# Gated cross-attention layers with a top-2 expert feed-forward and a dense feed-forward

A Trainium2 kernel in raw Bass, and a series of changes to it. Each change is traced through the code, then its result is given.

The kernel keeps `X`, 2048 rows in 16 tiles, in SBUF and passes it through gated attention, a feed-forward of 16 experts with two chosen per row, a layer that uses the mean context, and a dense feed-forward. For the experts, the tensor engine counts assignments with matmuls, and the vector engine turns the counts into row positions `pos`, one-hot tables `ohr` and `ohb` and the weight offsets `eoff`; matmuls over the two tables give the gather list, which the vector engine copies into `perm`. Then 48 blocks of 128 rows go through `blocks`, in which the tensor, scalar and vector engines hand each block on through semaphores such as `b_tx`, `b_xh` and `b_xl`. Each engine runs its own instruction stream. Order within an engine comes mostly from `Chain`, whose `done` waits for that engine's own completions, and order between engines comes from explicit `wait_ge` lines.

## The inputs

The reference program's inputs, by name, type and shape:

~~~text
x: float32 [2, 1024, 256]
ctx_1024: float32 [2, 64, 256]
g_xattn: float32 [2]
g_ffn: float32 [2]
L0_xattn_Wq: float32 [256, 256]
L0_xattn_bq: float32 [256]
L0_xattn_Wk: float32 [256, 256]
L0_xattn_bk: float32 [256]
L0_xattn_Wv: float32 [256, 256]
L0_xattn_bv: float32 [256]
L0_ffn_gate_w: float32 [256, 16]
L0_ffn_w1: float32 [16, 256, 128]
L0_ffn_w3: float32 [16, 256, 128]
L0_ffn_w2: float32 [16, 128, 256]
L1_xattn_W: float32 [256, 512]
L1_xattn_b: float32 [256]
L1_ffn_w1_w: float32 [1024, 256]
L1_ffn_w1_s: float32 [1024]
L1_ffn_w2_w: float32 [1024, 256]
L1_ffn_w2_s: float32 [1024]
L1_ffn_h1_w: float32 [1024, 1024]
L1_ffn_h1_s: float32 [1024]
L1_ffn_h2_w: float32 [1024, 1024]
L1_ffn_h2_s: float32 [1024]
L1_ffn_w3_w: float32 [256, 1024]
L1_ffn_w3_s: float32 [256]
~~~

## The kernel

This version passes the check below. Parts that the changes do not touch are left out, as marked.

~~~python
from contextlib import ExitStack
import concourse.bass as bass
from concourse import mybir
F32 = mybir.dt.float32
F32R = mybir.dt.float32r
I32 = mybir.dt.int32
U32 = mybir.dt.uint32
F16 = mybir.dt.float16
ALU = mybir.AluOpType
ACT = mybir.ActivationFunctionType
AX = mybir.AxisListType
P = 128
D = 256
DK = D // P
T = 2048
NT = T // P
TG = 4
GN = TG * P
NG = NT // TG
NB = 2
KEYS = 64
E = 16
H = 128
TOPK = 2
F = 1024
FK = F // P
PANEL = 512
NPAN = FK + 2 * 2 * FK + DK * FK * P // PANEL
EXP_COLS = DK * 2 * H + D
EPS = 1e-5
NBLK = T * TOPK // P + E
LATE = 16
C_BQ, C_BK, C_S1, C_S2, C_H1, C_H2, C_N = 0, 2, 4, 12, 20, 28, 36
R_BV, R_B1, R_S3, R_G, R_N = 0, 256, 512, 768, 772
K_TRI, K_R = 0, P
K_B = K_R + P
K_E = K_B + NBLK
K_TOK = K_E + E
K_SEG = K_TOK + NT
K_N = K_SEG + E * NT
class Chain:
    def __init__(self, eng, sem):
        self.eng, self.sem, self.n = eng, sem, 0
    def __call__(self, ins):
        self.n += 1
        ins.then_inc(self.sem, 1)
    def done(self):
        self.eng.wait_ge(self.sem, self.n)
    def restart(self):
        self.done()
        self.eng.sem_clear(self.sem)
        self.n = 0
def flamingo_kernel(nc, x, ctxT, cols, rows, wq, wkT, wvT, gate, experts, w1T, w2T, panels, consts, identity, out):
    with ExitStack() as ctx:
        at = [nc.sbuf_base + (-nc.sbuf_base) % 32]
        def place(name, shape, dt=F32, offset=None):
            size = 4
            for n in shape[1:]:
                size *= n
            if offset is None:
                offset = at[0]
                at[0] += size + -size % 32
            return nc.alloc_sbuf_tensor_at(name, shape, dt, offset=offset), offset + size
        def psum(name):
            return ctx.enter_context(nc.psum_tensor(name, [P, 512], F32))
        def sem(name):
            return ctx.enter_context(nc.semaphore(name))
# ... lines 68 to 74 left out
        X, _ = place("X", [P, NT, D])
# ... lines 76 to 87 left out
        W1l, _ = place("W1l", [P, DK, D], F32R)
        ident, _ = place("ident", [P, P])
        colv, _ = place("colv", [P, C_N])
        tg, _ = place("tg", [P, 4])
        w3s, _ = place("w3s", [P, D])
        crow, _ = place("crow", [P, NB, D])
        stats, _ = place("stats", [P, TG, 6])
        LN = 4
        mv, _ = place("mv", [P, LN, TG, 2])
        veps, _ = place("veps", [P, LN, TG])
        nmean, _ = place("nmean", [P, LN, TG])
        rstd, _ = place("rstd", [P, LN, TG])
        nmr, _ = place("nmr", [P, LN, TG])
        mhalf, _ = place("mhalf", [P, TG])
        ones, _ = place("ones", [1, P])
        unused, _ = place("unused", [1, 1])
        wtop, _ = place("wtop", [P, NT, TOPK])
        slots, _ = place("slots", [P, TOPK, NT], U32)
        perm, _ = place("perm", [P, NBLK], U32)
        eoff, _ = place("eoff", [1, NBLK + 6], I32)
        diff, _ = place("diff", [P, NPAN])
        flagf, _ = place("flagf", [P, 2])
        flag, _ = place("flag", [P, 1], I32)
        assert at[0] <= nc.sbuf_usable_end, (at[0], nc.sbuf_usable_end)
        def over(start, end):
            top = [start]
            def put(name, shape, dt=F32):
                size = 2 if dt == F16 else 4
                for n in shape[1:]:
                    size *= n
                offset = top[0]
                top[0] += size + -size % 32
                assert top[0] <= end, (name, top[0], end)
                return nc.alloc_sbuf_tensor_at(name, shape, dt, offset=offset)
            return put
        e_off = w_end - 4 * LATE * PANEL
        put = over(e_off, b_end)
        EH, EL = put("EH", [P, E * EXP_COLS], F32R), put("EL", [P, E * EXP_COLS], F32R)
# ... lines 126 to 137 left out
        QK = put("QK", [P, DK, P])
        qkrow = put("qkrow", [1, NB, TG, KEYS])
        V = put("V", [KEYS, NB, D])
        csum = put("csum", [P, DK * NB])
        xb = put("xb", [P, NG, TG, D])
        NES = 4
        ES = put("ES", [P, NES, EXP_COLS])
# ... lines 145 to 155 left out
        lt = put("lt", [P, NT, E])
        eq = put("eq", [P, TOPK, E, NT])
        both = put("both", [P, E, NT])
        m8 = put("m8", [P, NT, 8])
        ix8 = put("ix8", [P, NT, 8], U32)
        ixf = put("ixf", [P, NT, TOPK])
        mxr, rden, wsum = (put(n, [P, NT]) for n in ("mxr", "rden", "wsum"))
        kr16, kb16 = put("kr16", [P, P], F16), put("kb16", [P, NBLK], F16)
        prow, pblk = put("prow", [P, TOPK * NT], F16), put("pblk", [P, TOPK * NT], F16)
        put = over(row_off, xa_off)
        blk_eq = put("blk_eq", [1, NBLK, E])
        put = over(xa_off, xa_off + 8 * TG * D)
        inc, pos = put("inc", [P, E, NT]), put("pos", [P, E, NT])
        picked = put("picked", [P, TOPK, E, NT])
        cnt, cmod, padded, pinc, pbase = (put(n, [P, E]) for n in ("cnt", "cmod", "padded", "pinc", "pbase"))
        posf = put("posf", [P, TOPK * NT])
        cnti, prowi = put("cnti", [P, E], U32), put("prowi", [P, TOPK * NT], U32)
        ohb = put("ohb", [P, TOPK, NT, NBLK], F16)
        esum = put("esum", [1, NBLK])
        put = over(xt_off, sg_off)
        ohr = put("ohr", [P, TOPK * NT, P], F16)
        kc = nc.alloc_sbuf_tensor_at("kc", [P, K_N], F32, offset=wlo_off)
        STAGES = 4
# ... lines 179 to 220 left out
        xb_dram = nc.dram_tensor("xb_dram", (T, D), F32, kind="Internal").ap()
        ys_dram = nc.dram_tensor("ys_dram", (NBLK * P, D), F32, kind="Internal").ap()
        SETUP_LOADS = 11
        BODY = 8
        def blocks(eng, turn, last, before=None):
            first, count = 4, (NPAN - LATE - 4) // BODY
            for i in range(-1, first):
                if before and i == 0:
                    before(i, i)
                turn(i, i)
            with eng.Fori(0, count) as j:
                if before:
                    before(BODY * j + first, first)
                for c in range(first, first + BODY):
                    turn(BODY * j + c, c)
            for i in range(first + BODY * count, last + 1):
                if before and (i - first) % BODY == 0:
                    before(i, i)
                turn(i, i)
        def panel_stage(c):
            c %= STAGES
            return stage[:, c, :] if c < 2 else stage2[:, c - 2, :]
        def panel_place(w):
            if w < NPAN - LATE:
                return Wr[:, w * PANEL:(w + 1) * PANEL]
            return Wlo[:, w % 2, :]
        def hold(eng, i):
            if not isinstance(i, int):
                eng.sem_inc(held, 1)
        def tiles(g):
            return lambda j: X[:, bass.ds(g * TG + j, 1), :].rearrange("p a d -> p (a d)")
        def group(g):
            return X[:, bass.ds(g * TG, TG), :]
        @block.sync
        def _(eng):
            def load_expert(e):
                if e >= NES:
                    eng.wait_ge(pool_el, e - NES + 1)
                eng.dma_start(ES[:, e % NES, :], experts[e]).then_inc(dma_exp[e % NES], 16)
# ... lines 260 to 277 left out
            def sp_block(i, c):
                whole = isinstance(i, int)
                if c == -1:
                    eng.wait_ge(dve_perm, 1)
                    for b in range(2, STAGES):
                        eng.dma_start(panel_stage(b), panels[b]).then_inc(dma_pan[b], 16)
# ... lines 284 to 289 left out
            def ys_blocks(i):
                return ys_dram.rearrange("(b p) d -> b p d", p=P)[i]
# ... lines 292 to 298 left out
            def store_result(g):
                eng.wait_ge(f_out, g + 1)
                eng.dma_start(out_tiles[:, g * TG:(g + 1) * TG, :], outb[:, :, :]).then_inc(f_dma, 16)
# ... lines 302 to 316 left out
        def _(eng):
# ... lines 318 to 326 left out
            def factors(which, g):
                eng.wait_ge(ln_var[which], g + 1)
                if not (isinstance(g, int) and g == 0):
                    eng.wait_ge(ln_done[which], TG * g)
                eng.tensor_tensor(rstd[:, which, :], veps[:, which, :], mhalf[:, :], ALU.pow).then_inc(ln_rstd[which], 1)
                eng.wait_ge(ln_rstd[which], 2 * g + 1)
                eng.tensor_tensor(nmr[:, which, :], nmean[:, which, :], rstd[:, which, :],
                                  ALU.mult).then_inc(ln_rstd[which], 1)
            done = [0]
            def split_low(n):
                for e in range(done[0], min(E, done[0] + n)):
                    eng.wait_ge(act_eh, e + 1)
                    eng.tensor_tensor(EL[:, e * EXP_COLS:(e + 1) * EXP_COLS], ES[:, e % NES, :],
                                      EH[:, e * EXP_COLS:(e + 1) * EXP_COLS].bitcast(F32),
                                      ALU.subtract).then_inc(pool_el, 1)
                done[0] += n
            factors(0, 0)
            for k in range(NG + 2):
# ... lines 345 to 349 left out
                split_low(1)
            eng.wait_ge(dve_perm, 1)
            eng.wait_ge(dma_xb, 16 * NG)
            for i in range(NBLK):
# ... lines 354 to 367 left out
            def add_row(g):
                eng.wait_ge(ln_done[2], TG * (g + 1))
                b = g // (NG // NB)
                eng.tensor_tensor(group(g), group(g), crow[:, b:b + 1, :].to_broadcast([P, TG, D]),
                                  ALU.add).then_inc(n_row, 1)
# ... lines 373 to 381 left out
            def late_panels(first, last):
                for w in range(first, last):
                    eng.wait_ge(dma_pan[w % 2], 16 * (NPAN // STAGES + w // 2 + 1))
                    eng.tensor_copy(Wr[:, (NPAN - LATE + w) * PANEL:(NPAN - LATE + w + 1) * PANEL],
                                    stage[:, w % 2, :]).then_inc(pool_late, 1)
# ... lines 387 to 393 left out
            def low_panels(g, first, last):
                with eng.Fori(first // 2, last // 2) as j:
                    for b in range(2):
                        eng.wait_ge(dma_pan[b], (g * (NPAN // 2) + j) * 16 + (NPAN // STAGES + LATE // 2 + 1) * 16)
                        eng.wait_ge(lo_used, g * NPAN + 2 * j + (b + 1))
                        eng.tensor_tensor(Wlo[:, b, :], stage[:, b, :],
                                          Wr[:, bass.ds((2 * j + b) * PANEL, PANEL)].bitcast(F32),
                                          ALU.subtract).then_inc(lo_ready, 1)
            def add_residual(g):
                eng.wait_ge(f_w3r, 2 * g + 3)
                eng.tensor_tensor(outb[:, :, :], outb[:, :, :], group(g), ALU.add).then_inc(f_out, 1)
            def front(g):
                gather_rows(g)
                factors(2, g)
                add_row(g)
# ... lines 409 to 422 left out
            with eng.Else():
                for g in range(NG):
# ... lines 425 to 427 left out
                    add_residual(g)
        def statistics(eng, own, src, which, g, make=None):
            for j in range(TG):
                if make:
# ... lines 432 to 441 left out
            own.done()
            eng.tensor_scalar(veps[:, which, :], mv[:, which, :, 1], EPS, None, ALU.add).then_inc(ln_var[which], 1)
        def normalise(eng, src, dst, which, g):
            eng.wait_ge(ln_rstd[which], 2 * g + 2)
            hold(eng, g)
            for j in range(TG):
                ins = eng.activation(dst(j), src(j), ACT.Identity, bias=nmr[:, which, j:j + 1],
                                     scale=rstd[:, which, j:j + 1])
                ins.then_inc(ln_done[which], 1)
        @block.vector
        def _(eng):
# ... lines 453 to 466 left out
            own.done()
            eng.memset(eoff[:, :], 0).then_inc(dve_setup, 1)
            def rest_of_setup():
                eng.wait_ge(pe_setup, 4)
# ... lines 471 to 473 left out
                own(eng.tensor_scalar(crow[:, :, :], bank[3][:, :].rearrange("p (b d) -> p b d", b=NB), tg[:, 1:2],
                                      None, ALU.mult))
                own.done()
                eng.memset(diff[:, :], 0.0).then_inc(dve_setup, 1)
                own(eng.tensor_copy(W1h[:, :, :], W1s[:, :, :]))
                own.done()
                own(eng.tensor_tensor(W1l[:, :, :], W1s[:, :, :], W1h[:, :, :].bitcast(F32), ALU.subtract))
            def scores_shifted(g):
                eng.wait_ge(pe_s, g + 1)
                sc = bank[2][:, 0:TG * KEYS].rearrange("p (t n) -> p t n", t=TG)
                own(eng.reduce_max(mx[:, :], sc, AX.X))
                own.done()
                eng.tensor_tensor(pr[:, g % 2, :, :], sc, mx[:, :].unsqueeze(2).to_broadcast([P, TG, KEYS]),
                                  ALU.subtract).then_inc(dve_s, 1)
            def weights_sum(g):
                eng.wait_ge(act_p, g + 1)
                own(eng.reduce_sum(den[:, :], pr[:, g % 2, :, :], AX.X))
                own.done()
                own(eng.reciprocal(den[:, :], den[:, :]))
                own.done()
                own(eng.tensor_scalar(coef[:, :], den[:, :], tg[:, 0:1], None, ALU.mult))
                own.done()
            def attended(g):
                def make(j):
                    eng.wait_ge(pe_o, 2 * g + j // 2 + 1)
                    own(eng.scalar_tensor_tensor(tiles(g)(j), bank[4 + j // 2][:, (j % 2) * D:(j % 2 + 1) * D],
                                                 coef[:, j:j + 1], tiles(g)(j), ALU.mult, ALU.add))
                statistics(eng, own, tiles(g), 1, g, make)
            def residual(g):
                eng.wait_ge(ln_done[1], TG * (g + 1))
                own(eng.scalar_tensor_tensor(group(g), xb[:, g, :, :], tg[:, 2:3], group(g), ALU.mult, ALU.add))
            c_r, c_b = kc[:, K_R:K_R + P], kc[:, K_B:K_B + NBLK]
            c_e, c_tok, c_seg = kc[:, K_E:K_E + E], kc[:, K_TOK:K_TOK + NT], kc[:, K_SEG:K_SEG + E * NT]
            def logits_shifted(g):
                eng.wait_ge(pe_lg, g + 1)
                lg = bank[6 + g % 2][:, 0:TG * E].rearrange("p (t e) -> p t e", t=TG)
                ts = slice(g * TG, (g + 1) * TG)
                own(eng.reduce_max(mxr[:, ts], lg, AX.X))
                own.done()
                eng.tensor_tensor(lt[:, ts, :], lg, mxr[:, ts].unsqueeze(2).to_broadcast([P, TG, E]),
                                  ALU.subtract).then_inc(dve_lt, 1)
            def two_largest(g):
                eng.wait_ge(act_lt, g + 1)
                ts = slice(g * TG, (g + 1) * TG)
                own(eng.reduce_sum(rden[:, ts], lt[:, ts, :], AX.X))
                own.done()
                own(eng.reciprocal(rden[:, ts], rden[:, ts]))
                own.done()
                own(eng.tensor_tensor(lt[:, ts, :], lt[:, ts, :], rden[:, ts].unsqueeze(2).to_broadcast([P, TG, E]),
                                      ALU.mult))
                own.done()
# ... lines 525 to 529 left out
                own.done()
                own(eng.tensor_copy(ixf[:, ts, :], ix8[:, ts, 0:TOPK]))
                own.done()
                for r in range(TOPK):
                    own(eng.tensor_tensor(eq[:, r, :, ts], c_e.unsqueeze(2).to_broadcast([P, E, TG]),
                                          ixf[:, ts, r].unsqueeze(1).to_broadcast([P, E, TG]), ALU.is_equal))
                own.done()
                eng.tensor_tensor(both[:, :, ts], eq[:, 0, :, ts], eq[:, 1, :, ts], ALU.add).then_inc(dve_both, 1)
            for k in range(NG + 3):
# ... lines 539 to 552 left out
                    residual(k - 2)
                if k == 3:
                    own(eng.tensor_copy(kr16[:, :], c_r))
                    own(eng.tensor_copy(kb16[:, :], c_b))
                if k >= 3:
                    two_largest(k - 3)
            own(eng.tensor_tensor(wsum[:, :], m8[:, :, 0], m8[:, :, 1], ALU.add))
            own.done()
            own(eng.reciprocal(wsum[:, :], wsum[:, :]))
            own.done()
            own(eng.tensor_scalar(wsum[:, :], wsum[:, :], tg[:, 2:3], None, ALU.mult))
            own.done()
            own(eng.tensor_tensor(wtop[:, :, :], m8[:, :, 0:TOPK], wsum[:, :].unsqueeze(2).to_broadcast([P, NT, TOPK]),
                                  ALU.mult))
            rank = bank[0][:, 0:E * NT].rearrange("p (e t) -> p e t", e=E)
            eng.wait_ge(pe_rank, 1)
            own(eng.tensor_tensor_scan(inc[:, :, :].rearrange("p e t -> p (e t)"), c_seg, bank[1][:, 0:E * NT], 0.0,
                                       ALU.mult, ALU.add))
            own.done()
            own(eng.tensor_scalar(cnt[:, :], inc[:, :, NT - 1], float(P - 1), None, ALU.add))
            own.done()
            own(eng.tensor_copy(cnti[:, :], cnt[:, :]))
            own.done()
            own(eng.tensor_scalar(cnti[:, :], cnti[:, :], P - 1, None, ALU.bitwise_and))
            own.done()
            own(eng.tensor_copy(cmod[:, :], cnti[:, :]))
            own.done()
            own(eng.tensor_tensor(padded[:, :], cnt[:, :], cmod[:, :], ALU.subtract))
            own.done()
            own(eng.tensor_tensor_scan(pinc[:, :], kc[:, K_SEG + 1:K_SEG + 2].to_broadcast([P, E]), padded[:, :], 0.0, ALU.mult, ALU.add))
            own(eng.tensor_tensor(pos[:, :, :], rank, inc[:, :, :], ALU.add))
            own.done()
            own(eng.tensor_tensor(pbase[:, :], pinc[:, :], padded[:, :], ALU.subtract))
            own.done()
            own(eng.tensor_tensor(pos[:, :, :], pos[:, :, :], pbase[:, :].unsqueeze(2).to_broadcast([P, E, NT]), ALU.add))
            own.done()
            for r in range(TOPK):
                own(eng.tensor_tensor(picked[:, r, :, :], eq[:, r, :, :], pos[:, :, :], ALU.mult))
            own.done()
            for r in range(TOPK):
                own(eng.reduce_sum(posf[:, r * NT:(r + 1) * NT], picked[:, r, :, :].rearrange("p e t -> p t e"), AX.X))
            own.done()
            own(eng.tensor_copy(slots[:, :, :].rearrange("p r t -> p (r t)"), posf[:, :]))
            own.done()
            own(eng.tensor_scalar(prowi[:, :], slots[:, :, :].rearrange("p r t -> p (r t)"), P - 1, None,
                                  ALU.bitwise_and))
            own.done()
            own(eng.tensor_copy(prow[:, :], prowi[:, :]))
            own.done()
            own(eng.tensor_tensor(pblk[:, :], posf[:, :], prow[:, :], ALU.subtract))
            own.done()
            for r in range(TOPK):
                ns = slice(r * NT, (r + 1) * NT)
                own(eng.tensor_tensor(ohr[:, ns, :], kr16[:, :].unsqueeze(1).to_broadcast([P, NT, P]),
                                      prow[:, ns].unsqueeze(2).to_broadcast([P, NT, P]), ALU.is_equal))
                own(eng.tensor_tensor(ohb[:, r, :, :], kb16[:, :].unsqueeze(1).to_broadcast([P, NT, NBLK]),
                                      pblk[:, ns].unsqueeze(2).to_broadcast([P, NT, NBLK]), ALU.is_equal))
                own.done()
                ins = eng.tensor_tensor(ohb[:, r, :, :], ohb[:, r, :, :],
                                        c_tok.unsqueeze(2).to_broadcast([P, NT, NBLK]), ALU.mult)
                ins.then_inc(dve_oh, 1)
            eng.wait_ge(pe_perm, 1)
            eng.tensor_copy(perm[:, :], bank[2][:, 0:NBLK]).then_inc(dve_perm, 1)
            own(eng.tensor_tensor(blk_eq[:, :, :], pinc[0:1, :].unsqueeze(1).to_broadcast([1, NBLK, E]),
                                  c_b[0:1, :].unsqueeze(2).to_broadcast([1, NBLK, E]), ALU.is_le))
            own.done()
            own(eng.reduce_sum(esum[:, :], blk_eq[:, :, :], AX.X))
            own.done()
            own(eng.tensor_scalar(esum[:, :], esum[:, :], float(E - 1), float(EXP_COLS), ALU.min, ALU.mult))
            own.done()
            eng.tensor_copy(eoff[:, 2:2 + NBLK], esum[:, :]).then_inc(dve_perm, 1)
            def low_x(i, b):
                eng.wait_ge(b_xh, i + 1)
                eng.tensor_tensor(bxl[:, b, :, :], bank[b][:, 0:DK * P].rearrange("p (k n) -> p k n", k=DK),
                                  bxh[:, b, :, :].bitcast(F32), ALU.subtract).then_inc(b_xl, 1)
            def product(i, b):
                eng.wait_ge(b_si, i + 1)
                eng.tensor_tensor(bh[:, b, :], bank[2 + b][:, H:2 * H], bsg[:, b, :], ALU.mult).then_inc(b_h, 1)
            def low_h(i, b):
                eng.wait_ge(b_hh, i + 1)
                eng.tensor_tensor(bhl[:, b, :], bank[4 + b][:, 0:P], bhh[:, b, :].bitcast(F32),
                                  ALU.subtract).then_inc(b_hl, 1)
            def check_panel(w, c, rounded):
                eng.wait_ge(act_pan, w + 1)
                eng.scalar_tensor_tensor(panel_stage(c), panel_stage(c), 1.0, rounded.bitcast(F32), ALU.mult,
                                         ALU.not_equal, accum_out=diff[:, bass.ds(w, 1)]).then_inc(dve_pan, 1)
            def dve_block(i, c):
                whole = isinstance(i, int)
                if not whole or i + 1 < NBLK:
                    low_x(i + 1, (c + 1) % 2)
                if not whole:
                    check_panel(i - 1, c - 1, Wr[:, bass.ds((i - 1) * PANEL, PANEL)])
                elif i - 1 in range(NPAN):
                    check_panel(i - 1, c - 1, panel_place(i - 1))
                if not whole or 0 <= i < NBLK:
                    product(i, c % 2)
                if not whole or 1 <= i <= NBLK:
                    low_h(i - 1, (c - 1) % 2)
            eng.wait_ge(dve_perm, 2)
            blocks(eng, dve_block, NBLK + 1)
            own(eng.reduce_max(flagf[:, 0:1], diff[:, :], AX.X))
            own.done()
            eng.tensor_scalar(flagf[:, 0:1], flagf[:, 0:1], 1.0, None, ALU.min).then_inc(dve_flag, 1)
            own.restart()
            def x2(g):
                def make(j):
                    eng.wait_ge(dma_yg[j], 16 * TOPK * g + 16 * TOPK)
                    for r, src in enumerate((xn, y2)):
                        if r:
                            own.done()
                        w = wtop[:, bass.ds(g * TG + j, 1), r:r + 1].rearrange("p a b -> p (a b)")
                        own(eng.scalar_tensor_tensor(tiles(g)(j), src[:, j, :], w, tiles(g)(j), ALU.mult, ALU.add))
                statistics(eng, own, tiles(g), 2, g, make)
            def low3(g):
                for k in range(DK):
                    eng.wait_ge(n_h3, DK * g + k + 1)
                    ins = eng.tensor_tensor(xTl[:, k, :], bank[6 + k][:, :], xTh[:, k, :].bitcast(F32), ALU.subtract)
                    if k < DK - 1:
                        own(ins)
                ins.then_inc(n_l3, 1)
            def x3(g):
                def make(j):
                    if j % 2 == 0:
                        eng.wait_ge(n_row, g + 1)
                        eng.wait_ge(n_p1, 2 * g + j // 2 + 1)
                        rows_ = X[:, bass.ds(g * TG + j, 2), :].rearrange("p a d -> p (a d)")
                        own(eng.scalar_tensor_tensor(rows_, bank[6 + j // 2][:, :], tg[:, 1:2], rows_, ALU.mult, ALU.add))
                statistics(eng, own, tiles(g), 3, g, make)
            def low4(g):
                for k in range(DK):
                    eng.wait_ge(n_h4, DK * g + k + 1)
                    ins = eng.tensor_tensor(xTl[:, k, :], bank[6 + k][:, :], xTh[:, k, :].bitcast(F32), ALU.subtract)
                    if k < DK - 1:
                        own(ins)
                ins.then_inc(n_l4, 1)
            def ffn(g, more):
                g3 = 3 * g
                for m in range(FK + 1):
# ... lines 691 to 694 left out
                    if m > 0:
                        eng.wait_ge(f_hh[m - 1], g + 1)
                        eng.tensor_tensor(hA[1][:, m - 1, :], sg[:, (m - 1) % 3, :], hA[0][:, m - 1, :].bitcast(F32),
                                          ALU.subtract).then_inc(f_hl[m - 1], 1)
                for layer, h in ((1, hB), (2, hA)):
                    for m in range(FK):
# ... lines 701 to 706 left out
                        eng.tensor_tensor(h[1][:, m, :], sg[:, r, :], h[0][:, m, :].bitcast(F32),
                                          ALU.subtract).then_inc(f_hl[m], 1)
                        if more and layer == 1 and m == 1:
                            x2(g + 1)
# ... lines 711 to 716 left out
                for q in range(2):
                    eng.wait_ge(f_w3[q], g + 1)
                    ins = eng.tensor_tensor(outb[:, 2 * q:2 * q + 2, :], bank[4 + q][:, :].rearrange("p (t d) -> p t d", t=2),
                                            w3s[:, :].unsqueeze(1).to_broadcast([P, 2, D]), ALU.mult)
                    ins.then_inc(f_w3r, 1)
                own.restart()
# ... lines 723 to 731 left out
        def _(eng):
            own = Chain(eng, act_own)
            def norm(src, dst, which, g):
                normalise(eng, src, dst, which, g)
            done = [0]
            def split_high(n):
                for e in range(done[0], min(E, done[0] + n)):
                    eng.wait_ge(dma_exp[e % NES], 16 * (e // NES + 1))
                    eng.activation(EH[:, e * EXP_COLS:(e + 1) * EXP_COLS], ES[:, e % NES, :],
                                   ACT.Copy).then_inc(act_eh, 1)
                done[0] += n
# ... lines 743 to 747 left out
            def empty(dst, b, ready, n, done_sem):
                eng.wait_ge(ready, n)
                for k in range(DK):
                    ins = eng.activation(dst[:, k, :], bank[b + k][:, :], ACT.Copy)
                    ins.then_inc(done_sem, 1)
# ... lines 753 to 777 left out
            def high_x(i, b):
                eng.wait_ge(b_tx, i + 1)
                eng.activation(bxh[:, b, :, :].rearrange("p k n -> p (k n)"), bank[b][:, 0:DK * P],
                               ACT.Copy).then_inc(b_xh, 1)
            def silu(i, b):
                eng.wait_ge(b_gu, i + 1)
                eng.activation(bsg[:, b, :], bank[2 + b][:, 0:H], ACT.Silu).then_inc(b_si, 1)
            def high_h(i, b):
                eng.wait_ge(b_th, i + 1)
                eng.activation(bhh[:, b, :], bank[4 + b][:, 0:P], ACT.Copy).then_inc(b_hh, 1)
            def rows_out(i, b, c4):
                eng.wait_ge(b_y, i + 1)
                eng.wait_ge(dma_ys[c4 % 4], 16 * (i // 4) + 16 if isinstance(i, int) else 4 * (i - c4) + 16 * (c4 // 4) + 16)
                eng.activation(yb[:, c4 % 4, :], bank[6 + b][:, 0:D], ACT.Copy).then_inc(b_ye, 1)
            def round_panel(w, c):
                eng.wait_ge(dma_pan[c % STAGES], 16 * (w // STAGES) + 16 if isinstance(w, int)
                            else 4 * (w - c) + 16 * (c // STAGES) + 16)
                dst = panel_place(w) if isinstance(w, int) else Wr[:, bass.ds(w * PANEL, PANEL)]
                if isinstance(w, int) and w >= NPAN - LATE + 2:
                    eng.wait_ge(dve_pan, w - 1)
                hold(eng, w)
                eng.activation(dst, panel_stage(c), ACT.Copy).then_inc(act_pan, 1)
            def act_block(i, c):
                whole = isinstance(i, int)
                if not whole or i + 1 < NBLK:
                    high_x(i + 1, (c + 1) % 2)
                if not whole or i in range(NPAN):
                    round_panel(i, c)
                if not whole or 0 <= i < NBLK:
                    silu(i, c % 2)
                if not whole or 1 <= i <= NBLK:
                    high_h(i - 1, (c - 1) % 2)
                if not whole or 2 <= i <= NBLK + 1:
                    rows_out(i - 2, c % 2, c - 2)
            eng.activation(unused[:, :], ones[:, 0:1], ACT.Silu)
            blocks(eng, act_block, NBLK + 1)
            def norm3(g):
                norm(tiles(g), lambda j: xn[:, j, :], 2, g)
            def norm4(g):
                norm(tiles(g), lambda j: xn[:, j, :], 3, g)
            def high(g, ready, done_sem):
                eng.wait_ge(ready, g + 1)
                for k in range(DK):
                    eng.activation(xTh[:, k, :], bank[6 + k][:, :], ACT.Copy).then_inc(done_sem, 1)
            def ffn(g, more):
                g3 = 3 * g
                for m in range(FK + 1):
                    if m < FK:
                        eng.wait_ge(f_pe[m], g3 + 1)
                        if m < 3:
                            eng.wait_ge(f_hl[m + 5], g3 + 1)
                        else:
                            eng.wait_ge(f_hl[m - 3], g3 + 1 + 1)
                        eng.activation(sg[:, m % 3, :], bank[2 * (m % 2)][:, :], ACT.Silu,
                                       scale=colv[:, C_S1 + m:C_S1 + m + 1]).then_inc(f_act[m], 1)
                    if m > 0:
# ... lines 834 to 860 left out
        def _(eng):
            mm = eng.matmul
            def three(dst, lhs, rhs, first, last):
                mm(dst, lhs[0], rhs[1], start=first, stop=False)
                mm(dst, lhs[1], rhs[0], start=False, stop=False)
                return mm(dst, lhs[0], rhs[0], start=False, stop=last)
# ... lines 867 to 880 left out
            def rest_of_setup():
                for b in range(NB):
                    dst = bank[7][0:KEYS, b * D:(b + 1) * D]
                    mm(dst, ones[:, 0:KEYS], rowv[:, R_BV:R_BV + D], start=True, stop=False)
                    for k in range(DK):
                        mm(dst, ctxTs[:, k, b * KEYS:(b + 1) * KEYS], WvT[:, k, :], start=False, stop=k == DK - 1)
                mm(bank[6][:, 0:D + 4], ones[:, :], rowv[:, R_S3:R_G + 4], start=True, stop=True).then_inc(pe_setup, 1)
                for b in range(NB):
                    dst = bank[3][:, b * D:(b + 1) * D]
                    mm(dst, ones[:, :], rowv[:, R_B1:R_B1 + D], start=True, stop=False)
                    for k in range(DK):
                        ins = mm(dst, cmean[:, k * NB + b, :], W2T[:, k, :], start=False, stop=k == DK - 1)
                ins.then_inc(pe_setup, 1)
            def transposes(src, b, which, g, sem_done):
                for j in range(TG):
                    eng.wait_ge(ln_done[which], TG * g + j + 1)
                    for k in range(DK):
                        ins = eng.transpose(bank[b + k][:, j * P:(j + 1) * P], src[:, j, k * P:(k + 1) * P], ident[:, :])
                ins.then_inc(sem_done, 1)
            def scores(g):
                b = g // (NG // NB)
                eng.wait_ge(act_xaT, 2 * g + 2)
                eng.wait_ge(dve_s, g)
                mm(bank[2][:, 0:TG * KEYS], ones[:, :], qkrow[:, b, :, :].rearrange("p t n -> p (t n)"),
                   start=True, stop=False, skip_group_check=True)
                for j in range(TG):
# ... lines 907 to 921 left out
            def logits(g):
                eng.wait_ge(act_xbT, 2 * g + 2)
                if g >= 2:
                    eng.wait_ge(dve_lt, g - 1)
                for j in range(TG):
                    for k in range(DK):
                        ins = mm(bank[6 + g % 2][:, j * E:(j + 1) * E], xbT[:, k, j * P:(j + 1) * P], gw[:, k, :],
                                 start=k == 0, stop=k == DK - 1)
                ins.then_inc(pe_lg, 1)
# ... lines 931 to 944 left out
                if 1 <= k <= NG:
                    attend(k - 1)
                if k < NG:
                    scores(k)
                if k == 0:
                    rest_of_setup()
                if k >= 2:
                    if k >= NG:
                        eng.wait_ge(act_xbT, 2 * (k - 2))
                    transposes(xb[:, k - 2, :, :], 0, 1, k - 2, pe_xbT)
                    logits(k - 2)
            eng.wait_ge(dve_both, NG)
            rhs = both[:, :, :].rearrange("p e t -> p (e t)")
            mm(bank[0][:, 0:E * NT], kc[:, K_TRI:K_TRI + P], rhs, start=True, stop=True)
            mm(bank[1][:, 0:E * NT], ones128[:, :], rhs, start=True, stop=True).then_inc(pe_rank, 1)
            for n in range(TOPK * NT):
                if n % NT == 0:
                    eng.wait_ge(dve_oh, n // NT + 1)
                ins = mm(bank[2][:, 0:NBLK], ohr[:, n, :], ohb[:, n // NT, n % NT, :], start=n == 0, stop=n == TOPK * NT - 1)
            ins.then_inc(pe_perm, 1)
            def load_offsets(i, c):
                _, values = nc.values_load_multi_w_load_instructions(
                    eoff[0:1, bass.ds(i, BODY + 2)], engines=(mybir.EngineType.PE,), min_val=0, max_val=(E - 1) * EXP_COLS,
                    skip_runtime_bounds_check_because="DVE has bounded them")
                offsets.clear()
                offsets.update({c - 2 + n: v for n, v in enumerate(values)})
            def x_columns(i, b, c4):
                eng.wait_ge(dma_xg[c4 % 4], 16 * (i // 4) + 16 if isinstance(i, int) else 4 * (i - c4) + 16 * (c4 // 4) + 16)
                if not isinstance(i, int) or i >= 2:
                    eng.wait_ge(b_xl, i - 1)
                for k in range(DK):
                    ins = eng.transpose(bank[b][:, k * P:(k + 1) * P], xg[:, c4 % 4, k * P:(k + 1) * P], ident[:, :])
                ins.then_inc(b_tx, 1)
# ... lines 978 to 986 left out
            def h_columns(i, b):
                eng.wait_ge(b_h, i + 1)
                if not isinstance(i, int) or i >= 2:
                    eng.wait_ge(b_hl, i - 1)
                eng.transpose(bank[4 + b][:, 0:P], bh[:, b, :], ident[:, :]).then_inc(b_th, 1)
            def down(i, b, at_):
                eng.wait_ge(b_hl, i + 1)
                if not isinstance(i, int) or i >= 2:
                    eng.wait_ge(b_ye, i - 1)
                w = bass.ds(at_ + 2 * DK * H, D)
                three(bank[6 + b][:, 0:D], (bhh[:, b, :], bhl[:, b, :]), (EH[:, w], EL[:, w]), True, True).then_inc(b_y, 1)
            def pe_block(i, c):
                whole = isinstance(i, int)
                if not whole or i + 1 < NBLK:
                    x_columns(i + 1, (c + 1) % 2, c + 1)
                if not whole or 0 <= i < NBLK:
                    gate_up(i, c % 2, offsets[c])
                if not whole or 1 <= i <= NBLK:
                    h_columns(i - 1, (c - 1) % 2)
                if not whole or 2 <= i <= NBLK + 1:
                    down(i - 2, c % 2, offsets[c - 2])
            offsets = {}
            eng.wait_ge(dve_perm, 2)
            eng.wait_ge(pool_el, E)
            blocks(eng, pe_block, NBLK + 1, load_offsets)
            def T3(g):
                if not (isinstance(g, int) and g == 0):
                    eng.wait_ge(n_l4, g)
                transposes(xn, 6, 2, g, n_T)
            def part1(g):
                eng.wait_ge(n_l3, g + 1)
                for j in range(TG):
                    dst = bank[6 + j // 2][:, (j % 2) * D:(j % 2 + 1) * D]
                    for k in range(DK):
                        ins = three(dst, (xTh[:, k, j * P:(j + 1) * P], xTl[:, k, j * P:(j + 1) * P]),
                                    (W1h[:, k, :], W1l[:, k, :]), k == 0, k == DK - 1)
                    if j % 2:
                        ins.then_inc(n_p1, 1)
            def T4(g):
                transposes(xn, 6, 3, g, n_T4)
            def ffn(g, more, general):
                g3 = 3 * g
                panel = [0]
                def low_part(count):
                    w = panel[0]
                    panel[0] += 1
                    eng.wait_ge(lo_ready, g * NPAN + (w + 3))
                    return Wlo[:, w % 2, :]
                for m in range(FK):
# ... lines 1036 to 1042 left out
                    w = Wr[:, m * PANEL:(m + 1) * PANEL].rearrange("p (u k n) -> p u k n", u=2, k=DK)
                    lo = low_part(1).rearrange("p (u k n) -> p u k n", u=2, k=DK) if general else None
                    for u in range(2):
                        dst = bank[2 * (m % 2) + u][:, :]
# ... lines 1047 to 1055 left out
                for layer, h in ((1, hA), (2, hB)):
                    if layer == 2:
                        eng.wait_ge(pool_late, LATE)
                    for m in range(FK):
# ... lines 1060 to 1066 left out
                        for q in range(2):
                            lo = low_part(1).rearrange("p (k n) -> p k n", k=4) if general else None
                            for kk in range(4):
                                k = 4 * q + kk
# ... lines 1071 to 1137 left out
def kernel(**inputs):
    import numpy as np
    import concourse.bacc as bacc
    from concourse import mybir as mb
    from concourse.bass_utils import run_bass_kernel_spmd
    v = {k: np.asarray(a) for k, a in inputs.items()}
    con = np.ascontiguousarray
    def vec(a):
        return con(a.reshape(-1, P).T)
    def row(a):
        return a.reshape(1, -1)
    experts = np.concatenate([
        np.stack([v["L0_ffn_w1"].reshape(E, DK, P, H), v["L0_ffn_w3"].reshape(E, DK, P, H)], 3)
        .transpose(0, 2, 1, 3, 4).reshape(E, P, DK * 2 * H), v["L0_ffn_w2"]], 2)
    def kxm(w):
        return w.T.reshape(w.shape[1] // P, P, w.shape[0] // P, P)
    w12 = np.stack([kxm(v["L1_ffn_w1_w"]), kxm(v["L1_ffn_w2_w"])], 0)
    w12 = w12.transpose(3, 2, 0, 1, 4).reshape(FK, P, PANEL)
    hs = [kxm(v[n]).transpose(2, 1, 0, 3).reshape(FK, P, 2, PANEL).transpose(0, 2, 1, 3).reshape(2 * FK, P, PANEL)
          for n in ("L1_ffn_h1_w", "L1_ffn_h2_w")]
    w3 = v["L1_ffn_w3_w"].T.reshape(FK // 2, 2, P, D).transpose(0, 2, 1, 3).reshape(FK // 2, P, PANEL)
    arrays = {
        "x": v["x"].reshape(T, D),
        "ctxT": v["ctx_1024"].reshape(NB * KEYS, D).T,
        "cols": np.concatenate([vec(v[n]) for n in ("L0_xattn_bq", "L0_xattn_bk", "L1_ffn_w1_s", "L1_ffn_w2_s",
                                                    "L1_ffn_h1_s", "L1_ffn_h2_s")], 1),
        "rows": np.concatenate([row(v[n]) for n in ("L0_xattn_bv", "L1_xattn_b", "L1_ffn_w3_s", "g_xattn", "g_ffn")], 1),
        "wq": v["L0_xattn_Wq"],
        "wkT": v["L0_xattn_Wk"].T,
        "wvT": v["L0_xattn_Wv"].T,
        "gate": v["L0_ffn_gate_w"],
        "experts": experts,
        "w1T": v["L1_xattn_W"][:, :D].T,
        "w2T": v["L1_xattn_W"][:, D:].T,
        "panels": np.concatenate([w12, *hs, w3], 0),
    }
    r, seg = np.arange(P), np.arange(E * NT) % NT != 0
    arrays["consts"] = np.concatenate([
        (r[:, None] < r[None, :]) - 1, np.tile(r, (P, 1)), np.tile(np.arange(NBLK) * P, (P, 1)), np.tile(np.arange(E), (P, 1)),
        np.arange(NT)[None, :] * P + r[:, None], np.tile(seg, (P, 1))], 1).astype(np.float32)
    arrays["identity"] = np.eye(P, dtype=np.float32)
    arrays = {k: con(a) for k, a in arrays.items()}
    nc = bacc.Bacc("TRN2", target_bir_lowering=False, num_devices=1)
    args = [nc.dram_tensor(k, a.shape, mb.dt.from_np(a.dtype), kind="ExternalInput").ap() for k, a in arrays.items()]
    out = nc.dram_tensor("out", (T, D), F32, kind="ExternalOutput").ap()
    flamingo_kernel(nc, *args, out)
    got = run_bass_kernel_spmd(nc, [arrays], core_ids=[0])
    return got.results[0]["out"].reshape(v["x"].shape)
~~~

## The check

Each version is built for the chip and then run in the instruction-level simulator with its race detector on. The run must end, and the outputs must be finite and agree with the reference within bounds. A version can fail by a data race (a PSUM bank conflict among them), a semaphore race, a deadlock, NaN or inf, wrong values, a read of memory that it has not written, or a refusal by the build. The simulator fills memory that was never written with NaN and refuses most reads of bytes that still belong to an earlier tile.

## Change 1, to the kernel above

~~~diff
--- before.py
+++ after.py
@@ -100,7 +100,6 @@
         nmr, _ = place("nmr", [P, LN, TG])
         mhalf, _ = place("mhalf", [P, TG])
         ones, _ = place("ones", [1, P])
-        unused, _ = place("unused", [1, 1])
         wtop, _ = place("wtop", [P, NT, TOPK])
         slots, _ = place("slots", [P, TOPK, NT], U32)
         perm, _ = place("perm", [P, NBLK], U32)
@@ -565,6 +564,7 @@
             own(eng.tensor_tensor(wtop[:, :, :], m8[:, :, 0:TOPK], wsum[:, :].unsqueeze(2).to_broadcast([P, NT, TOPK]),
                                   ALU.mult))
             rank = bank[0][:, 0:E * NT].rearrange("p (e t) -> p e t", e=E)
+            tot = bank[1][:, 0:E * NT].rearrange("p (e t) -> p e t", e=E)
             eng.wait_ge(pe_rank, 1)
             own(eng.tensor_tensor_scan(inc[:, :, :].rearrange("p e t -> p (e t)"), c_seg, bank[1][:, 0:E * NT], 0.0,
                                        ALU.mult, ALU.add))
@@ -583,6 +583,7 @@
             own(eng.tensor_tensor(pos[:, :, :], rank, inc[:, :, :], ALU.add))
             own.done()
             own(eng.tensor_tensor(pbase[:, :], pinc[:, :], padded[:, :], ALU.subtract))
+            own(eng.tensor_tensor(pos[:, :, :], pos[:, :, :], tot, ALU.subtract))
             own.done()
             own(eng.tensor_tensor(pos[:, :, :], pos[:, :, :], pbase[:, :].unsqueeze(2).to_broadcast([P, E, NT]), ALU.add))
             own.done()
@@ -600,27 +601,29 @@
             own(eng.tensor_copy(prow[:, :], prowi[:, :]))
             own.done()
             own(eng.tensor_tensor(pblk[:, :], posf[:, :], prow[:, :], ALU.subtract))
+            own(eng.tensor_tensor(ohr[:, :, :], kr16[:, :].unsqueeze(1).to_broadcast([P, TOPK * NT, P]),
+                                  prow[:, :].unsqueeze(2).to_broadcast([P, TOPK * NT, P]), ALU.is_equal))
             own.done()
             for r in range(TOPK):
-                ns = slice(r * NT, (r + 1) * NT)
-                own(eng.tensor_tensor(ohr[:, ns, :], kr16[:, :].unsqueeze(1).to_broadcast([P, NT, P]),
-                                      prow[:, ns].unsqueeze(2).to_broadcast([P, NT, P]), ALU.is_equal))
                 own(eng.tensor_tensor(ohb[:, r, :, :], kb16[:, :].unsqueeze(1).to_broadcast([P, NT, NBLK]),
-                                      pblk[:, ns].unsqueeze(2).to_broadcast([P, NT, NBLK]), ALU.is_equal))
-                own.done()
+                                      pblk[:, r * NT:(r + 1) * NT].unsqueeze(2).to_broadcast([P, NT, NBLK]),
+                                      ALU.is_equal))
+            own.done()
+            for r in range(TOPK):
                 ins = eng.tensor_tensor(ohb[:, r, :, :], ohb[:, r, :, :],
                                         c_tok.unsqueeze(2).to_broadcast([P, NT, NBLK]), ALU.mult)
                 ins.then_inc(dve_oh, 1)
+            own(eng.tensor_tensor(blk_eq[:, :, :], pinc[0:1, :].unsqueeze(1).to_broadcast([1, NBLK, E]),
+                                  c_b[0:1, :].unsqueeze(2).to_broadcast([1, NBLK, E]), ALU.is_le))
+            own.done()
+            own(eng.reduce_sum(esum[:, :], blk_eq[:, :, :], AX.X))
+            own.done()
+            own(eng.tensor_scalar(esum[:, :], esum[:, :], float(E - 1), float(EXP_COLS), ALU.min, ALU.mult))
+            own.done()
+            own(eng.tensor_copy(eoff[:, 2:2 + NBLK], esum[:, :]))
+            own.done()
             eng.wait_ge(pe_perm, 1)
             eng.tensor_copy(perm[:, :], bank[2][:, 0:NBLK]).then_inc(dve_perm, 1)
-            own(eng.tensor_tensor(blk_eq[:, :, :], pinc[0:1, :].unsqueeze(1).to_broadcast([1, NBLK, E]),
-                                  c_b[0:1, :].unsqueeze(2).to_broadcast([1, NBLK, E]), ALU.is_le))
-            own.done()
-            own(eng.reduce_sum(esum[:, :], blk_eq[:, :, :], AX.X))
-            own.done()
-            own(eng.tensor_scalar(esum[:, :], esum[:, :], float(E - 1), float(EXP_COLS), ALU.min, ALU.mult))
-            own.done()
-            eng.tensor_copy(eoff[:, 2:2 + NBLK], esum[:, :]).then_inc(dve_perm, 1)
             def low_x(i, b):
                 eng.wait_ge(b_xh, i + 1)
                 eng.tensor_tensor(bxl[:, b, :, :], bank[b][:, 0:DK * P].rearrange("p (k n) -> p k n", k=DK),
@@ -648,7 +651,7 @@
                     product(i, c % 2)
                 if not whole or 1 <= i <= NBLK:
                     low_h(i - 1, (c - 1) % 2)
-            eng.wait_ge(dve_perm, 2)
+            eng.wait_ge(dve_perm, 1)
             blocks(eng, dve_block, NBLK + 1)
             own(eng.reduce_max(flagf[:, 0:1], diff[:, :], AX.X))
             own.done()
@@ -809,7 +812,6 @@
                     high_h(i - 1, (c - 1) % 2)
                 if not whole or 2 <= i <= NBLK + 1:
                     rows_out(i - 2, c % 2, c - 2)
-            eng.activation(unused[:, :], ones[:, 0:1], ACT.Silu)
             blocks(eng, act_block, NBLK + 1)
             def norm3(g):
                 norm(tiles(g), lambda j: xn[:, j, :], 2, g)
@@ -957,9 +959,8 @@
             rhs = both[:, :, :].rearrange("p e t -> p (e t)")
             mm(bank[0][:, 0:E * NT], kc[:, K_TRI:K_TRI + P], rhs, start=True, stop=True)
             mm(bank[1][:, 0:E * NT], ones128[:, :], rhs, start=True, stop=True).then_inc(pe_rank, 1)
+            eng.wait_ge(dve_oh, TOPK)
             for n in range(TOPK * NT):
-                if n % NT == 0:
-                    eng.wait_ge(dve_oh, n // NT + 1)
                 ins = mm(bank[2][:, 0:NBLK], ohr[:, n, :], ohb[:, n // NT, n % NT, :], start=n == 0, stop=n == TOPK * NT - 1)
             ins.then_inc(pe_perm, 1)
             def load_offsets(i, c):
@@ -1006,7 +1007,7 @@
                 if not whole or 2 <= i <= NBLK + 1:
                     down(i - 2, c % 2, offsets[c - 2])
             offsets = {}
-            eng.wait_ge(dve_perm, 2)
+            eng.wait_ge(dve_perm, 1)
             eng.wait_ge(pool_el, E)
             blocks(eng, pe_block, NBLK + 1, load_offsets)
             def T3(g):
@@ -1173,7 +1174,7 @@
     }
     r, seg = np.arange(P), np.arange(E * NT) % NT != 0
     arrays["consts"] = np.concatenate([
-        (r[:, None] < r[None, :]) - 1, np.tile(r, (P, 1)), np.tile(np.arange(NBLK) * P, (P, 1)), np.tile(np.arange(E), (P, 1)),
+        r[:, None] < r[None, :], np.tile(r, (P, 1)), np.tile(np.arange(NBLK) * P, (P, 1)), np.tile(np.arange(E), (P, 1)),
         np.arange(NT)[None, :] * P + r[:, None], np.tile(seg, (P, 1))], 1).astype(np.float32)
     arrays["identity"] = np.eye(P, dtype=np.float32)
     arrays = {k: con(a) for k, a in arrays.items()}
~~~

The change drops the warm-up Silu, moves a subtraction from the `consts` triangle to the vector engine through `tot`, builds `ohr` in one instruction, and computes `eoff` before `perm`, leaving one `dve_perm` increment. Two things are to be checked: whether `pos` gets the same values from `rank`, `inc` and `tot`, and whether `dve_perm` at 1 implies that `eoff` and `perm` are both written.

With `(r[:, None] < r[None, :]) - 1`, the matmul into `bank[0]` gave each row the assignments on earlier rows of its tile minus the tile's total. With `r[:, None] < r[None, :]` it gives the first term alone, and `tot`, the `bank[1]` sums that the scan into `inc` also reads, is subtracted later. That subtraction stands between the `own.done()` after `rank` plus `inc` and the one before `pbase` is added. It takes one PSUM input, the most a VectorE instruction may take by the Trainium skill's PSUM page. `x_columns` rewrites `bank[1]` only behind `dve_perm`. All values are integers below 2^24, so `pos` is the same.

`eoff` is written through `own`, and `own.done()` follows. Then come `eng.wait_ge(pe_perm, 1)` and the copy into `perm` with `.then_inc(dve_perm, 1)`. Both `dve_oh` increments that `pe_perm` depends on are issued earlier. One increment therefore covers both buffers, and the sync, Pool, vector and tensor waits ask for 1. `ohr` is built through `own`, with two `own.done()` lines before the products that raise `dve_oh`. The dropped Silu carried no increment, and no printed line reads `unused`.

Verdict: it passes the check.

Result: the version passed the check.

## Change 2, to the kernel above

~~~diff
--- before.py
+++ after.py
@@ -600,19 +600,18 @@
             own(eng.tensor_copy(prow[:, :], prowi[:, :]))
             own.done()
             own(eng.tensor_tensor(pblk[:, :], posf[:, :], prow[:, :], ALU.subtract))
+            own(eng.tensor_tensor(ohr[:, :, :], kr16[:, :].unsqueeze(1).to_broadcast([P, TOPK * NT, P]),
+                                  prow[:, :].unsqueeze(2).to_broadcast([P, TOPK * NT, P]), ALU.is_equal))
             own.done()
             for r in range(TOPK):
-                ns = slice(r * NT, (r + 1) * NT)
-                own(eng.tensor_tensor(ohr[:, ns, :], kr16[:, :].unsqueeze(1).to_broadcast([P, NT, P]),
-                                      prow[:, ns].unsqueeze(2).to_broadcast([P, NT, P]), ALU.is_equal))
                 own(eng.tensor_tensor(ohb[:, r, :, :], kb16[:, :].unsqueeze(1).to_broadcast([P, NT, NBLK]),
-                                      pblk[:, ns].unsqueeze(2).to_broadcast([P, NT, NBLK]), ALU.is_equal))
-                own.done()
+                                      pblk[:, r * NT:(r + 1) * NT].unsqueeze(2).to_broadcast([P, NT, NBLK]),
+                                      ALU.is_equal))
+            own.done()
+            for r in range(TOPK):
                 ins = eng.tensor_tensor(ohb[:, r, :, :], ohb[:, r, :, :],
                                         c_tok.unsqueeze(2).to_broadcast([P, NT, NBLK]), ALU.mult)
                 ins.then_inc(dve_oh, 1)
-            eng.wait_ge(pe_perm, 1)
-            eng.tensor_copy(perm[:, :], bank[2][:, 0:NBLK]).then_inc(dve_perm, 1)
             own(eng.tensor_tensor(blk_eq[:, :, :], pinc[0:1, :].unsqueeze(1).to_broadcast([1, NBLK, E]),
                                   c_b[0:1, :].unsqueeze(2).to_broadcast([1, NBLK, E]), ALU.is_le))
             own.done()
~~~

The change builds `ohr` in one instruction, splits the `ohb` loop in two, and removes the vector engine's wait on `pe_perm` and its copy of `bank[2]` into `perm`. Two things are to be checked: whether `perm` is written before the transfers that use it as row indices, and whether `dve_perm` still reaches the value each of its waiters asks for.

In the kernel, `perm` gets its contents from `eng.tensor_copy(perm[:, :], bank[2][:, 0:NBLK]).then_inc(dve_perm, 1)`, behind `eng.wait_ge(pe_perm, 1)`. Both lines are gone. The 32 matmuls still leave the list in `bank[2]` and raise `pe_perm`, but it stays there, and the 48 words per partition that `place` gave `perm` are never filled. The Pool engine stands at `eng.wait_ge(dve_perm, 1)` in front of `for i in range(NBLK):`. The `eoff` copy now supplies that 1, so the row transfers take their indices from memory that was never written.

`dve_perm` had two increments and now has one. The sync and Pool engines ask for 1 and pass. The vector and tensor engines each ask for 2 in front of `blocks` and would stand for good, which is a second fault. A deadlock shows only when nothing can move any more. The Pool engine needs only 1, still moves, and reads `perm` first, so the unwritten read is what ends the run.

Verdict: it reads memory that it has not written, or goes out of bounds.

Result: the version read memory that it had not written, or went out of bounds.

~~~text
RuntimeError: Attempt to read data for sbuf tensor perm_80 (id: 37) accessed memory that's uninitialized
~~~

## Change 3, on top of change 1

~~~diff
--- before.py
+++ after.py
@@ -601,15 +601,14 @@
             own(eng.tensor_copy(prow[:, :], prowi[:, :]))
             own.done()
             own(eng.tensor_tensor(pblk[:, :], posf[:, :], prow[:, :], ALU.subtract))
-            own(eng.tensor_tensor(ohr[:, :, :], kr16[:, :].unsqueeze(1).to_broadcast([P, TOPK * NT, P]),
-                                  prow[:, :].unsqueeze(2).to_broadcast([P, TOPK * NT, P]), ALU.is_equal))
             own.done()
             for r in range(TOPK):
+                ns = slice(r * NT, (r + 1) * NT)
+                own(eng.tensor_tensor(ohr[:, ns, :], kr16[:, :].unsqueeze(1).to_broadcast([P, NT, P]),
+                                      prow[:, ns].unsqueeze(2).to_broadcast([P, NT, P]), ALU.is_equal))
                 own(eng.tensor_tensor(ohb[:, r, :, :], kb16[:, :].unsqueeze(1).to_broadcast([P, NT, NBLK]),
-                                      pblk[:, r * NT:(r + 1) * NT].unsqueeze(2).to_broadcast([P, NT, NBLK]),
-                                      ALU.is_equal))
-            own.done()
-            for r in range(TOPK):
+                                      pblk[:, ns].unsqueeze(2).to_broadcast([P, NT, NBLK]), ALU.is_equal))
+                own.done()
                 ins = eng.tensor_tensor(ohb[:, r, :, :], ohb[:, r, :, :],
                                         c_tok.unsqueeze(2).to_broadcast([P, NT, NBLK]), ALU.mult)
                 ins.then_inc(dve_oh, 1)
~~~

The change replaces the single instruction that fills `ohr` with one per `r`, and puts the comparisons and the product for `ohb` back into one loop. Two things are to be checked: whether each `dve_oh` increment comes after the `ohr` and `ohb` comparisons of its `r` have completed, and whether the tensor engine's wait for `dve_oh` at `TOPK` covers every slice its matmuls read.

For each `r`, the loop issues the `ohr[:, ns, :]` comparison and the `ohb[:, r, :, :]` comparison through `own`, then `own.done()`, then the product with `c_tok` that carries `.then_inc(dve_oh, 1)`. The Trainium skill's VectorE page says that program order alone does not make a read after a write on that engine safe; here `own.done()` waits for both comparisons before the product reads `ohb`. Their inputs `prow` and `pblk` are complete, because an `own.done()` stands after `pblk` and in front of the loop. The two passes touch separate halves, so the second pass overwrites nothing that the first one made. Each increment follows its own comparisons.

`TOPK` is 2 and `NT` is 16. `ns` covers indices 0 to 15 for `r` 0 and 16 to 31 for `r` 1. The tensor engine waits with `eng.wait_ge(dve_oh, TOPK)` and then reads `ohr[:, n, :]` and `ohb[:, n // NT, n % NT, :]` for `n` from 0 to 31. A count of 2 needs both products, so all 32 slices of each table are finished.

Verdict: it passes the check.

Result: the version passed the check.

## Change 4, to the kernel above

~~~diff
--- before.py
+++ after.py
@@ -809,7 +809,6 @@
                     high_h(i - 1, (c - 1) % 2)
                 if not whole or 2 <= i <= NBLK + 1:
                     rows_out(i - 2, c % 2, c - 2)
-            eng.activation(unused[:, :], ones[:, 0:1], ACT.Silu)
             blocks(eng, act_block, NBLK + 1)
             def norm3(g):
                 norm(tiles(g), lambda j: xn[:, j, :], 2, g)
@@ -957,9 +956,8 @@
             rhs = both[:, :, :].rearrange("p e t -> p (e t)")
             mm(bank[0][:, 0:E * NT], kc[:, K_TRI:K_TRI + P], rhs, start=True, stop=True)
             mm(bank[1][:, 0:E * NT], ones128[:, :], rhs, start=True, stop=True).then_inc(pe_rank, 1)
+            eng.wait_ge(dve_oh, TOPK)
             for n in range(TOPK * NT):
-                if n % NT == 0:
-                    eng.wait_ge(dve_oh, n // NT + 1)
                 ins = mm(bank[2][:, 0:NBLK], ohr[:, n, :], ohb[:, n // NT, n % NT, :], start=n == 0, stop=n == TOPK * NT - 1)
             ins.then_inc(pe_perm, 1)
             def load_offsets(i, c):
~~~

The change removes the scalar engine's Silu into `unused` and replaces the tensor engine's per-half waits on `dve_oh` with one wait for `TOPK` before the loop. Two things are to be checked: whether the vector engine issues all `TOPK` increments of `dve_oh` without first needing `pe_perm`, and whether no later instruction depends on the removed activation or on its write to `unused`.

The vector engine's loop over `r` runs twice, and each pass ends in a product with `.then_inc(dve_oh, 1)`. Inside a pass it waits only in `own.done()`, for its own comparisons, and the second pass writes the other 16 slices of `ohr` and the other half of `ohb`. `eng.wait_ge(pe_perm, 1)` stands after the loop. Both increments are therefore issued with no help from `pe_perm`. The tensor engine passes `eng.wait_ge(dve_oh, TOPK)` at 2, runs its 32 matmuls and raises `pe_perm`. The single wait is stricter than the old wait for 1 in front of the first 16, and no circle forms.

The removed activation wrote the 1 by 1 buffer `unused`, which `place` gave bytes of its own and which no printed line reads, and it carried no `.then_inc`, so no semaphore count changes. `silu(i, b)` issues its own Silu from `bank[2 + b]` into `bsg`. The Trainium skill's ScalarE page says that the compiler puts a table load before every activation that needs one, so that Silu does not need an earlier one to bring in its table.

Verdict: it passes the check.

Result: the version passed the check.
